# A change to a kernel

A Trainium2 kernel in Tile. Each change is traced through the code before it is run; then its result is given, and at the end why.

## The inputs

From the reference program:

~~~python
kernel_name = 'mk_xattn_ffn_d2_seqx_r4_1a9d7b'
~~~

The reference program's inputs, by name, type and shape:

~~~text
x: float32 [4, 512, 512]
ctx_1024: float32 [4, 512, 256]
L0_xattn_in_proj_w: float32 [512, 256]
L0_xattn_conv_w: float32 [512, 4]
L0_xattn_conv_b: float32 [512]
L0_xattn_x_proj_w: float32 [48, 512]
L0_xattn_dt_proj_w: float32 [512, 16]
L0_xattn_dt_proj_b: float32 [512]
L0_xattn_A_log: float32 [512, 16]
L0_xattn_D: float32 [512]
L0_ffn_gate_weight: float32 [64, 512]
L0_ffn_gate_up_proj: float32 [64, 384, 512]
L0_ffn_down_proj: float32 [64, 512, 192]
L0_ffn_similarity: float32 [64, 64]
L1_xattn_Wq: float32 [512, 2048]
L1_xattn_Wk: float32 [256, 2048]
L1_xattn_Wv: float32 [256, 2048]
L1_xattn_Wo: float32 [2048, 512]
L1_xattn_gq: float32 [128]
L1_xattn_gk: float32 [128]
L1_ffn_w1: float32 [2048, 512]
L1_ffn_w2: float32 [512, 2048]
~~~

## The kernel

This version passes the check below. Parts that the changes do not touch are left out, as marked.

~~~python
from contextlib import ExitStack
import concourse.bass as bass
import concourse.tile as tile
from concourse import mybir
from concourse._compat import with_exitstack
from concourse.masks import make_identity
F32 = mybir.dt.float32
F16 = mybir.dt.float16
BF16 = mybir.dt.bfloat16
I16 = mybir.dt.int16
I32 = mybir.dt.int32
U32 = mybir.dt.uint32
# ... lines 13 to 15 left out
PSUM = bass.MemoryType.PSUM
DRAM = bass.MemoryType.DRAM
P = 128
B, S, DM = 4, 512, 512
NT = B * S // P
NC = DM // P
CTX = 256
EPS = 1e-5
DS, DC, DR = 16, 4, 16
NG = 4
E, TOPK, SEL, FI = 64, 8, 4, 192
# ... lines 27 to 37 left out
H, HD = 16, 128
HG = 4
KEYS_LATE = [(b, h) for b in (2, 3) for h in range(8, H)]
DH = 2048
# ... lines 42 to 98 left out
        self.all = [pool.tile([P, 2, 4], F32, name=f"s_all{i}") for i in range(NT // 2)]
# ... lines 100 to 112 left out
class Gate:
    W = E + SEL
    def __init__(self, cm, x_all, w, dr, const, work, rows, turned, psum, stats):
        self.cm, self.x_all, self.dr, self.stats = cm, x_all, dr, stats
# ... lines 117 to 123 left out
    def norm(self, t):
# ... lines 125 to 127 left out
        nc.scalar.activation(xn, self.x_all[:, t, :], AF.Identity,
                             bias=self.stats.nmr[n][:, i:i + 1],
                             scale=self.stats.rstd[n][:, i:i + 1])
        nc.sync.dma_start(self.dr["xn"][t * P:(t + 1) * P, :], xn)
    def turn(self, t):
        xn = self.s[t]
        pt = self.s[t] = self.turned.tile([P, NC, P], F32, name="g_pt", tag="pt")
        for c in range(NC):
            self.nc.tensor.transpose(pt[:, c, :], xn[:, c * P:(c + 1) * P], self.cm.ident)
    def take(self, t):
        if t % 2 == 0:
            self.s["xT"] = self.work.tile([P, NC, 2, P], F32, name="g_xT")
        self.nc.scalar.copy(self.s["xT"][:, :, t % 2, :], self.s.pop(t))
    def logits(self, t):
        nc, xT = self.nc, self.s.pop("xT")
# ... lines 143 to 175 left out
def ssm_phase(ctx, cm, x_all, w, kv, router_stats):
    tc, nc = cm.tc, cm.nc
    pool = {n: ctx.enter_context(tc.tile_pool(name=f"a_p{n}", bufs=n)) for n in (1, 2, 3, 4, 5)}
    cp = ctx.enter_context(tc.tile_pool(name="a_const", bufs=1))
    small = ctx.enter_context(tc.tile_pool(name="a_small", bufs=2))
    dp = ctx.enter_context(tc.tile_pool(name="a_dram", bufs=1, space=DRAM))
    ps = ctx.enter_context(tc.tile_pool(name="a_ps", bufs=1, space=PSUM))
    py = ctx.enter_context(tc.tile_pool(name="a_py", bufs=1, space=PSUM))
# ... lines 184 to 186 left out
    SL = NC * NP
# ... lines 188 to 213 left out
    for at, rows_ in ((slice(0, DR), slice(0, DR)), (slice(R // 2, R), slice(DR, DR + 2 * DS))):
# ... lines 215 to 257 left out
    def take_conv_0(c):
# ... lines 259 to 264 left out
        nc.scalar.activation(u, pin, AF.Identity, bias=vecs["conv_b"][:, c:c + 1],
                             scale=vecs["conv_w"][:, c, DC - 1:])
# ... lines 267 to 280 left out
    def stats(b, c):
# ... lines 282 to 293 left out
    def silu_gz(b):
        s = st[b]
        for c in range(NC):
            gz = pool[4].tile([P, S], F32, name="gz")
            nc.scalar.activation(gz, x_all[:, b * NC + c, :], AF.Silu, bias=s["nmr"][:, c:c + 1],
                                 scale=s["rstd"][:, c:c + 1])
            s["gz"].append(gz)
        tables(nc)
    def project(b):
# ... lines 303 to 354 left out
    def values(b, n, Wv):
        g, kc = divmod(n, S // P)
        pv = pvs[b, n] = ps.tile([P, HG * HD], F32, name="pv")
        at = slice(kc * P, (kc + 1) * P)
        for k in range(KC):
            nc.tensor.matmul(pv, st[b]["ctx"][:, k, at], Wv[:, k, :], start=k == 0,
                             stop=k == KC - 1)
    def take_values(b, n):
        g, kc = divmod(n, S // P)
        v = pool[2].tile([P, HG * HD], F32, name="v")
        nc.scalar.copy(v, pvs.pop((b, n)))
        nc.sync.dma_start(kv["v"][b, g, :, kc, :], v)
# ... lines 367 to 375 left out
    def decays(q, early=False):
        if q < len(seq) and q not in dAs:
# ... lines 378 to 380 left out
            for j in range(2):
                n = 2 * i + j
                nc.scalar.activation(dAs[q][:, j, :], st[b]["delta"][c], AF.Exp,
                                     scale=negA[:, c, n:n + 1])
    def scan(q):
# ... lines 386 to 389 left out
        dA, dBu = dAs.pop(q), dBus.pop(q)
# ... lines 391 to 395 left out
    def turn_onto(yT, t, first, last):
        for lc in range(NC):
            nc.tensor.matmul(yT[:, lc, :], t[:, lc * P:(lc + 1) * P], cm.ident,
                             is_transpose=True, start=first and lc == 0, stop=last,
                             skip_group_check=True)
    def sums(q):
# ... lines 402 to 406 left out
        hc = hcs.pop(q)
# ... lines 408 to 411 left out
    def direct(b, c):
        st[b]["Du"] = pool[1].tile([P, S], F32, name="Du")
        nc.scalar.activation(st[b]["Du"], st[b]["u"][c], AF.Copy, scale=vecs["D"][:, c:c + 1])
# ... lines 415 to 420 left out
    def take_gate(b, c):
        s = st[b]
        s["gzT"] = pool[1].tile([P, NC, P], F32, name="gzT")
        nc.scalar.copy(s["gzT"], s["pgz"])
    def result(b, c):
        t = pool[1].tile([P, NC, P], F32, name="yg")
        nc.vector.tensor_tensor(t, yTs.pop((b, c)), st[b]["gzT"], ALU.mult)
        xv = x_all[:, b * NC:(b + 1) * NC, c * P:(c + 1) * P]
        nc.gpsimd.tensor_tensor(xv, xv, t, ALU.add)
    def ahead(b, s):
        if s in (6, 11, 16, 21):
            take_conv(b, s // 5 - 1)
        if s in (14, 16, 22, 24):
            stats(b, (14, 16, 22, 24).index(s))
# ... lines 435 to 448 left out
    def ahead_ends(b, s):
        if s in (22, 28):
            decays((b - 1) * SL + s + 2, early=True)
        if 0 < s < 21:
            c, j = divmod(s - 1, 5)
# ... lines 454 to 459 left out
        if s == 23:
            project(b)
# ... lines 462 to 483 left out
    for h, q in ((0, last_q - 8), (HG, last_q + 6), (2 * HG, last_q + 8), (3 * HG, last_q + 16)):
        key_at(q, True, keys.load, h, h + HG, pool[2], "dA")
    def key_steps(q, ends):
        for f, a in key_plan.pop((q, ends), ()):
# ... lines 488 to 498 left out
    project(0)
    take_project(0)
    rows(0, 0)
    for c in range(NC):
        stats(0, c)
# ... lines 504 to 516 left out
    for q, (b, c, i) in enumerate(seq):
        inputs(q + 2)
        ahead_of = b + 1 < B and q % 2 == 0 and q > 0
        if ahead_of:
            take_values(*last)
# ... lines 522 to 549 left out
        if q % 2:
            values((b + 1) % B, q % SL // 2, wvs[q // 8])
        elif q > 0 and not ahead_of:
            take_values(*last)
        last = (b + 1) % B, q % SL // 2
# ... lines 555 to 566 left out
    take_values(*last)
# ... lines 568 to 575 left out
def moe_phase(ctx, cm, x_all, w, kv, dr, router_stats, out):
# ... lines 577 to 580 left out
    keep = ctx.enter_context(tc.tile_pool(name="b_keep", bufs=1))
    dp = ctx.enter_context(tc.tile_pool(name="b_dram", bufs=1, space=DRAM))
    y_dram = dp.tile([ROWS[E], DM], F32, name="y_dram")
    z_dram = dp.tile([NOV * P, DM], F32, name="z_dram")
# ... lines 585 to 592 left out
    late = ctx.enter_context(tc.tile_pool(name="b_late", bufs=1))
    with ExitStack() as es:
        more = es.enter_context(tc.tile_pool(name="b_more", bufs=1))
        keys = Keys(cm, w, kv, cm.k_small, None, None, None)
        with tc.tile_pool(name="e_w", bufs=4) as wp:
            ex = Experts(cm, w, dr, y_dram, r, wp)
            route(cm, x_all, w, dr, router_stats, r, more, late, keys, ex)
            ctx_k = ex.run(tern, more, late, keys, kv)
# ... lines 601 to 604 left out
    with tc.manual_schedule():
        attend(cm, x_all, w, kv, y_dram, r["wk"], r["pos"], tern, late, ctx_k, keys.wk, out)
# ... lines 607 to 612 left out
def combine_slot(cm, pool, x_all, y_dram, wk, pos, t, k):
    nc = cm.nc
    yg = gather(nc, pool, "yg", DM, y_dram[:, :], pos[:, t, k:k + 1])
# ... lines 616 to 618 left out
def route(ctx, cm, x_all, w, dr, router_stats, r, more, late, keys, ex):
    tc, nc = cm.tc, cm.nc
    cp = ctx.enter_context(tc.tile_pool(name="r_const", bufs=1))
    p2 = ctx.enter_context(tc.tile_pool(name="r_p2", bufs=2))
    p3 = ctx.enter_context(tc.tile_pool(name="r_p3", bufs=3))
    ps = ctx.enter_context(tc.tile_pool(name="r_ps", bufs=1, space=PSUM))
# ... lines 625 to 628 left out
    LOW, SL = 11, TOPK
# ... lines 630 to 633 left out
    def iota(shape, name, pattern, mult=0, dtype=I32, long=False):
        t = late.tile(shape, dtype, name=name, tag="hq") if long else cp.tile(shape, dtype, name=name)
        gp.iota(t, pattern=pattern, base=0, channel_multiplier=mult)
        return t
    def cast(t, name, dtype=F32):
        f = c[name] = cp.tile(list(t.shape), dtype, name=name)
        act.copy(f, t)
# ... lines 641 to 650 left out
    def made(name, shape, pattern, mult=0, dtype=F32):
# ... lines 652 to 657 left out
    def lanes():
        c["lanes"] = cp.tile([E, P], F16, name="lanes")
        act.copy(c["lanes"], c["lane"][0:E, :].to_broadcast([E, P]))
# ... lines 661 to 668 left out
    heads = list(range(H // 2, H))
    banks = dict(pk="k", kpss="k")
    def load_keys():
        gp.dma_start(k_ctx, w["ctxT"][:, S:2 * S].rearrange("(k p) s -> p k s", p=P))
        keys.load(H // 2, H, late, "hid", gp)
    keys.row = lambda n: (late.tile([P, S], F32, name="k_kT", tag="hq") if n == "kT" else
# ... lines 675 to 677 left out
    def some_key(pk="k", kpss="g_plT"):
        banks.update(pk=pk, kpss=kpss)
        keys.task(1, heads.pop(0))
    m48 = r["m48"] = more.tile([P, NT, 2, E], F16, name="m48")
    mT = late.tile([E, NT, P], F16, name="mT", tag="Th")
# ... lines 683 to 685 left out
    def count(t):
# ... lines 687 to 690 left out
        h, i = divmod(t, HALF)
# ... lines 692 to 694 left out
    def take_mask(h):
        act.copy(mT[:, h * HALF:(h + 1) * HALF, :], c["mT", h])
# ... lines 697 to 758 left out
        at = slice(h * HALF, (h + 1) * HALF)
# ... lines 760 to 766 left out
        at = slice(h * HALF, (h + 1) * HALF)
        v = p2.tile([P, HALF, TOPK], I32, name="v")
        vec.tensor_scalar(v, top[:, at, :], -1.0, None, ALU.add)
        for out, op, by in ((col, ALU.arith_shift_right, 7), (lin, ALU.bitwise_and, P - 1)):
# ... lines 771 to 773 left out
    def onehots(t):
# ... lines 775 to 784 left out
        act.activation(ot, ol, AF.Copy, scale=c["tok"][:, t:t + 1])
        c["ot", t], c["ob", t] = ot, ob
    def tokens(t):
        if t == 0:
            c["list"] = pt2.tile([P, 3 * E], F32, name="plist", tag="pt")
        ot, ob = c.pop(("ot", t)), c.pop(("ob", t))
# ... lines 791 to 793 left out
    def totals():
        c["tot"] = small_psum([E, E])
        for t in range(NT):
            pe.matmul(c["tot"], c["ones"][:, 0:E], chosen[:, t, :], start=t == 0, stop=t == NT - 1)
    def places():
        d = p2.tile([E, E], F32, name="diag")
        vec.tensor_tensor(d, c["tot"], cm.ident[0:E, 0:E], ALU.mult)
# ... lines 801 to 804 left out
        ks = cp.tile([E, E], F32, name="keys")
        vec.scalar_tensor_tensor(ks, c["tot"], float(E), c["e"][0:E, :], ALU.mult, ALU.subtract)
        vec.tensor_scalar(ks, ks, key, None, ALU.is_gt)
        place = r["place"] = more.tile([E, 1], F32, name="place")
        vec.tensor_reduce(place, ks, AX.X, ALU.add)
        c["at"] = cp.tile([E, E], F16, name="at")
        vec.tensor_scalar(c["at"], c["e"][0:E, :], place, None, ALU.is_equal)
# ... lines 812 to 817 left out
    def to_places():
        ls = cp.tile([P, 3, E], F16, name="ls")
        act.copy(ls, c["list"].rearrange("p (a e) -> p a e", a=3))
# ... lines 821 to 824 left out
        act.copy(lT, pl)
# ... lines 826 to 856 left out
    for t in range(0, NT, 2):
# ... lines 858 to 879 left out
        elif casts:
            cast(*casts.pop(0))
# ... lines 882 to 915 left out
    assert not heads
class Keys:
    KC = CTX // P
    KB = S // P
# ... lines 920 to 924 left out
    def load(self, h0, h1, pool, tag, queue=None):
        t = pool.tile([P, self.KC, (h1 - h0) * HD], F32, name="k_w", tag=tag)
        for h in range(h0, h1, HG):
            cols = slice(h * HD, min(h + HG, h1) * HD)
            (queue or self.nc.sync).dma_start(t[:, :, cols.start - h0 * HD:cols.stop - h0 * HD],
                                   self.w["Wk"][:, cols].rearrange("(k p) e -> p k e", p=P))
        for h in range(h0, h1):
            self.wk[h] = t[:, :, (h - h0) * HD:(h - h0 + 1) * HD]
    def task(self, b, h):
        ctx, at = self.ctx(b)
        pk = self.psum([HD, S], "pk")
# ... lines 936 to 939 left out
    def evict(self):
# ... lines 941 to 943 left out
        sq, kT = self.row("sq"), self.row("kT")
        self.nc.scalar.activation(sq, pk, AF.Square)
        self.nc.scalar.activation(kT, pk, AF.Copy, scale=self.cm.gkq)
        self.nc.sync.dma_start(self.kv["k"][b, h], kT)
        self.pk, self.sq = None, (b * H + h, sq)
    def squares(self):
# ... lines 950 to 952 left out
        pss = self.psum([P, self.KB], "kpss")
        for j in range(self.KB):
# ... lines 955 to 957 left out
    def take(self):
# ... lines 959 to 961 left out
        if self.direct is None:
            ms = self.small.tile([P, self.KB], F32, name="k_ms")
        else:
            ms, self.direct = self.direct[:, 0:self.KB], self.direct[:, self.KB:]
        self.nc.scalar.activation(ms, pss, AF.Copy, bias=EPS, scale=1.0 / HD)
        if self.direct is None:
            self.nc.sync.dma_start(self.kv["ms"][:, i * self.KB:(i + 1) * self.KB], ms)
# ... lines 969 to 975 left out
class Expert:
    def __init__(self, cm, wp, sp, yp, ps, pg, po, w, xn_dram):
        self.cm, self.nc = cm, cm.nc
        self.wp, self.sp, self.yp, self.ps, self.pg, self.po = wp, sp, yp, ps, pg, po
# ... lines 980 to 985 left out
    def load_rows(self, s, toks):
        s["n"] = [t.shape[0] for t in toks]
        s["xg"] = [gather(self.nc, self.wp, f"xg{min(j, 1)}", DM, self.xn_dram[:, :], t)
                   for j, t in enumerate(toks)]
    def load_weights(self, s, widx):
# ... lines 991 to 993 left out
        s["wd"] = gather(nc, self.wp, "wd", 2 * DM, self.w["down"], widx).rearrange(
            "p (j h) -> p j h", j=2)
    def turn_x(self, s, j):
# ... lines 997 to 999 left out
        if j == 0:
            s["xT"] = self.sp.tile([P, NC, 3 * P], F32, name="xT")
        n = s["n"][j]
        pt = self.ps.tile([P, NC, P], F32, name="pt")
        for c in range(NC):
            nc.tensor.transpose(pt[:, c, 0:n], s["xg"][j][0:n, c * P:(c + 1) * P],
                                self.cm.ident[0:n, 0:n])
        out = s["xT"][:, :, j * P:j * P + n]
        (nc.vector.tensor_copy if j == 1 else nc.scalar.copy)(out, pt[:, :, 0:n])
    def gate_up(self, s, m):
# ... lines 1010 to 1016 left out
        for c in range(NC):
            nc.tensor.matmul(pg[:, 0:n], s["wg"][:, c, m * P:(m + 1) * P], s["xT"][:, c, 0:n],
# ... lines 1019 to 1025 left out
        else:
            nc.vector.tensor_tensor(h[:, 0, 0:n], sg[:, 0, 0:n], pg[:, 0:n], ALU.mult)
            nc.scalar.copy(h[0:FL, 1, 0:n], h[FL:, 1, 0:n])
    def down(self, s, outs):
        nc, n, h, wd, W = self.nc, s["n"], s["h"], s["wd"], DM // 2
# ... lines 1031 to 1034 left out
        pos = [self.po.tile([P, DM], F32, name="po") for _ in n]
# ... lines 1036 to 1048 left out
        for j, (m, out) in enumerate(zip(n, outs)):
            yo = self.yp.tile([P, DM], F32, name="yo")
            if narrow and j == 2:
                for (po, at), half, copy in zip(parts, halves,
                                                (nc.scalar.copy, nc.vector.tensor_copy)):
                    y = yo[half.start:half.start + m, 0:W]
                    copy(y, po)
                    nc.sync.dma_start(out[:, at], y)
            else:
                (nc.scalar.copy if j == 1 else nc.vector.tensor_copy)(yo[0:m, :], pos[j][0:m, :])
                nc.sync.dma_start(out, yo[0:m, :])
class Experts:
    def __init__(self, cm, w, dr, y_dram, r, wp):
        self.cm, self.w, self.dr, self.y_dram, self.r, self.wp = cm, w, dr, y_dram, r, wp
        self.st = [{} for _ in range(E)]
# ... lines 1064 to 1072 left out
    def run(self, tern, more, late, keys, kv):
        with ExitStack() as es:
            return self.run_in(es, tern, more, late, keys, kv)
    def run_in(self, ctx, tern, more, late, keys, kv):
        cm, ex, st = self.cm, self.ex, self.st
        tc = cm.tc
        ex.sp = ctx.enter_context(tc.tile_pool(name="e_s", bufs=2))
        ex.yp = ctx.enter_context(tc.tile_pool(name="e_y", bufs=3))
        ex.ps = ctx.enter_context(tc.tile_pool(name="e_ps", bufs=2, space=PSUM))
        ex.pg = ctx.enter_context(tc.tile_pool(name="e_pg", bufs=3, space=PSUM))
        ex.po = ctx.enter_context(tc.tile_pool(name="e_po", bufs=3, space=PSUM))
        tp = ctx.enter_context(tc.tile_pool(name="e_t", bufs=2))
        kp = ctx.enter_context(tc.tile_pool(name="e_k", bufs=1))
        key_list, ctx_k = key_tasks(keys, self.w, kp, late, ex.ps)
        slots, norms = slot_tasks(cm, self.dr, kv, self.r, more, ex.ps)
# ... lines 1088 to 1090 left out
        held = []
# ... lines 1092 to 1094 left out
        for i in range(E + 2):
# ... lines 1096 to 1098 left out
            for m in range(3):
                if 1 <= i <= E:
                    ex.gate_up(st[i - 1], m)
                if m == 0 and held:
                    held.pop()()
                if i < E:
                    ex.turn_x(st[i], m)
            if i >= 2 and key_list:
                key_list.pop(0)()
            if i >= 2:
                ends = list(range(ROWS[i - 2], ROWS[i - 1], P)) + [ROWS[i - 1]]
                ex.down(st[i - 2], [self.y_dram[r0:r1, :] for r0, r1 in zip(ends, ends[1:])])
                while tasks and not held and done < (i - 1) * many / QUOTA:
                    left = tasks.pop(0)()
# ... lines 1113 to 1118 left out
def key_tasks(keys, w, pool, late, ps):
# ... lines 1120 to 1124 left out
    keys.psum = lambda shape, name: ps.tile(shape, F32, name=name, tag="pt")
    keys.ctx = lambda b: (ctx[b], 0)
    def load(b0, h0, b, h):
        if b != b0:
            t = ctx[b] = late.tile([P, CTX // P, S], F32, name="k_ctx",
                                   tag="hq" if b > late_b else "Th")
            nc.sync.dma_start(t, w["ctxT"][:, b * S:(b + 1) * S].rearrange("(k p) s -> p k s",
                                                                           p=P))
        if h // (2 * HG) != h0 // (2 * HG):
            h0 = h // (2 * HG) * 2 * HG
            keys.load(h0, h0 + 2 * HG, late, "hid")
# ... lines 1136 to 1144 left out
def slot_tasks(cm, dr, kv, r, pool, ps):
# ... lines 1146 to 1153 left out
    def rooms():
        place, room, nov = r["place"], r["room"], r["nov"]
        t = pool.tile([E, 1], F32, name="s_t")
        for n, (less, end) in enumerate(LESS):
            out = room if n == 0 else t
            vec.tensor_scalar(out, place, float(end), float(less), ALU.is_lt, ALU.mult)
# ... lines 1160 to 1166 left out
        for n, (less, end) in enumerate(LESS):
            out = first if n == 0 else t
            vec.tensor_scalar(out, place, float(end), float(less), ALU.min, ALU.mult)
# ... lines 1170 to 1178 left out
    def many():
        pp = ps.tile([1, 1], F32, name="pmany", tag="pt")
        pe.matmul(pp, r["nov"], cm.ones[0:E, 0:1], start=True, stop=True)
        vec.tensor_copy(r["many"], pp)
    def row(name):
        d = pool.tile([E, E], F32, name="s_diag")
        vec.tensor_scalar(d, cm.ident[0:E, 0:E], c[name], None, ALU.mult)
        def left():
            pp = ps.tile([P, E], F32, name="prow", tag="pt")
# ... lines 1188 to 1202 left out
    def remap(q):
        at = slice(q * NC, (q + 1) * NC)
        pt = ps.tile([E, NC, P], F32, name="pwT", tag="pt")
        for j in range(NC):
            pe.transpose(pt[:, j, :], wt[:, q * NC + j, :], cm.ident)
        wT = pool.tile([E, NC, P], F32, name="s_wT")
        act.copy(wT, pt)
        def left():
            pw = ps.tile([P, NC, E], F32, name="pw", tag="pt")
            for j in range(NC):
                pe.matmul(pw[:, j, :], wT[:, j, :], r["map"], start=True, stop=True)
            act.copy(wt[:, at, :], pw)
# ... lines 1215 to 1241 left out
    KB = S // P
    late = {b * H + h for b, h in KEYS_LATE}
    cols = []
    for k in range(B * H + 1):
        if k < B * H and k not in late:
            if not cols or cols[-1][1] < k * KB:
                cols.append([k * KB, k * KB])
            cols[-1][1] += KB
    n = sum(c1 - c0 for c0, c1 in cols)
    def key_norms(step):
        if step == 0:
            c["rk"] = pool.tile([P, n], F32, name="krk")
            at = 0
            for c0, c1 in cols:
                nc.sync.dma_start(c["rk"][:, at:at + c1 - c0], kv["ms"][:, c0:c1])
                at += c1 - c0
        elif step == 1:
            rsqrt(nc, pool, c["rk"], c["rk"], "k")
            return lambda: None
        else:
            a0, a1 = (step - 2) * P, min((step - 1) * P, n)
            pt = ps.tile([P, P], F32, name="kpt", tag="pt")
            pe.transpose(pt[0:a1 - a0, :], c["rk"][:, a0:a1], cm.ident)
            rows = pool.tile([P, P], F32, name="krows")
            act.copy(rows[0:a1 - a0, :], pt[0:a1 - a0, :])
# ... lines 1267 to 1280 left out
def rest(ctx, cm, x_all, w, xn_dram, z_dram, r, many):
    tc, nc = cm.tc, cm.nc
    vec, gp = nc.vector, nc.gpsimd
    cp = ctx.enter_context(tc.tile_pool(name="o_const", bufs=1))
    p2 = ctx.enter_context(tc.tile_pool(name="o_p2", bufs=2))
    shape = [P, NT, TOPK]
    def iota(shape, name, pattern, mult=0, dtype=F32):
# ... lines 1288 to 1300 left out
    with tc.tile_pool(name="o_ps", bufs=1, space=PSUM) as ps:
# ... lines 1302 to 1357 left out
        for name, op, by in (("blk", ALU.arith_shift_right, 7), ("lin", ALU.bitwise_and, P - 1)):
# ... lines 1359 to 1382 left out
    zero = cp.tile([P, DM], F32, name="o_zero")
# ... lines 1384 to 1387 left out
    ps = ctx.enter_context(tc.tile_pool(name="o_eps", bufs=1, space=PSUM))
# ... lines 1389 to 1391 left out
        at = wp.tile([P, 2], I32, name="o_at")
# ... lines 1393 to 1400 left out
class Ternary:
# ... lines 1402 to 1408 left out
    def tasks(self, pool, ps):
        cm, nc = self.cm, self.cm.nc
        L = NC * DH // (2 * NC)
        def load(n, c):
# ... lines 1413 to 1416 left out
            else:
                k = L // DM
# ... lines 1419 to 1422 left out
        loads = [(n, c) for n in range(2) for _ in range(2) for c in range(2 * NC)]
        ready = []
        def fetch():
            if loads:
                ready.append(load(*loads.pop(0)))
        def add(n, c):
            nc.vector.tensor_reduce(self.part[n][:, c:c + 1], ready.pop(0), AX.X, ALU.add,
                                    apply_absolute_value=True)
            fetch()
        def mean(n):
            one = pool.tile([P, 1], F32, name="wone")
            nc.vector.tensor_reduce(one, self.part[n], AX.X, ALU.add)
            def left():
                pm = ps.tile([P, 1], F32, name="pm", tag="pt")
                nc.tensor.matmul(pm, cm.ones, one, start=True, stop=True)
                nc.vector.tensor_scalar(self.mean[n], pm, 1.0 / (DM * DH), EPS, ALU.mult, ALU.max)
                nc.vector.reciprocal(self.ws[n], self.mean[n])
            return left
        def round_(n, c):
            t = ready.pop(0)
            nc.vector.tensor_scalar(t, t, self.ws[n], 1.0, ALU.mult, ALU.min)
            nc.vector.tensor_scalar(t, t, -1.0, MAGIC, ALU.max, ALU.add)
            nc.scalar.activation(self.out[n][:, c * L:(c + 1) * L], t, AF.Copy, bias=-MAGIC)
# ... lines 1446 to 1452 left out
def quantize(nc, out, t, scale):
    nc.vector.tensor_scalar(t, t, scale, MAGIC, ALU.mult, ALU.add)
    nc.gpsimd.tensor_scalar(out, t, -MAGIC, 1.0, ALU.add, ALU.mult)
@with_exitstack
def attend(ctx, cm, x_all, w, kv, y_dram, wk, pos, tern, late, ctx_k, wk_k, out):
    tc, nc = cm.tc, cm.nc
    pool = {n: ctx.enter_context(tc.tile_pool(name=f"c_p{n}", bufs=n)) for n in (1, 2, 3, 4, 7)}
    small = ctx.enter_context(tc.tile_pool(name="c_small", bufs=3))
    pmm = ctx.enter_context(tc.tile_pool(name="c_pmm", bufs=3, space=PSUM))
    psc = ctx.enter_context(tc.tile_pool(name="c_psc", bufs=2, space=PSUM))
    ptr = ctx.enter_context(tc.tile_pool(name="c_ptr", bufs=2, space=PSUM))
    pav = ctx.enter_context(tc.tile_pool(name="c_pav", bufs=1, space=PSUM))
    W4 = HG * HD
    KB = S // P
    NG4 = H // HG
    half = pool[1].tile([P, HG], F32, name="half")
    nc.vector.memset(half, -0.5)
    groups = [(b, g) for b in range(B) for g in range(NG4)]
    heads = [(b, g, h) for b, g in groups for h in range(HG)]
    xnTs, st = {}, {}
    ks, vs, eTs, oTs, es = {}, {}, {}, {}, {}
    rows = [(t, k) for t in range(NT) for k in range(TOPK)]
    ygs = []
    def fetch(n, into=None):
        for _ in range(n):
            t, k = rows.pop(0)
            yg = pool[4].tile([P, DM], F32, name="yg") if into is None else into
# ... lines 1480 to 1483 left out
    def add(n):
        for _ in range(n):
            yg, t, k = ygs.pop(0)
            nc.vector.scalar_tensor_tensor(x_all[:, t, :], yg, wk[:, t, k:k + 1], x_all[:, t, :],
                                           ALU.mult, ALU.add)
    def stats(t, name):
# ... lines 1490 to 1498 left out
    def normed(t, name):
        mv, rstd = st.pop((name, t))
        xn = st[name, t] = pool[1].tile([P, DM], F32, name=f"xn_{name}")
        nc.vector.tensor_scalar(xn, x_all[:, t, :], mv[:, 0:1], rstd, ALU.subtract, ALU.mult)
        return xn
    def turn_x(t):
        xn = st.pop(("c", t))
        pt = ptr.tile([P, NC, P], F32, name="pt")
        for c in range(NC):
            nc.tensor.transpose(pt[:, c, :], xn[:, c * P:(c + 1) * P], cm.ident)
        xnTs[t] = pool[4].tile([P, NC, P], F32, name="xnT")
        nc.scalar.copy(xnTs[t], pt)
    def load_q(j):
        if j < len(groups):
            b, g = groups[j]
            s = st[b, g] = {}
            s["Wq"] = pool[2].tile([P, NC, W4], F32, name="Wq")
            nc.sync.dma_start(s["Wq"], w["Wq"][:, g * W4:(g + 1) * W4].rearrange(
# ... lines 1517 to 1523 stand in the diff
        if n < len(heads):
# ... lines 1525 to 1537 stand in the diff
            nc.gpsimd.tensor_tensor(kT, kT, rk, ALU.mult)
            ks[n] = kT
    def queries(b, g, i):
        s = st[b, g]
        pq = pmm.tile([P, HG, HD], F32, name="pq", tag="pmm")
        for c in range(NC):
            nc.tensor.matmul(pq.rearrange("p h d -> p (h d)"), xnTs[b * NC + i][:, c, :],
                             s["Wq"][:, c, :], start=c == 0, stop=c == NC - 1)
        sq = pool[1].tile([P, HG, HD], F32, name="sq")
        nc.scalar.activation(sq, pq, AF.Square)
        s["q"] = pq, sq
    def norm_q(b, g):
        pq, sq = st[b, g]["q"]
        ms = small.tile([P, HG], F32, name="qms")
        nc.vector.tensor_reduce(ms, sq, AX.X, ALU.add)
        rq = small.tile([P, HG], F32, name="rq")
        nc.gpsimd.tensor_scalar(ms, ms, 1.0 / HD, EPS, ALU.mult, ALU.add)
        nc.gpsimd.tensor_tensor(rq, ms, half, ALU.pow)
        st[b, g]["q"] = pq, rq
    def scale_q(b, g):
        pq, rq = st[b, g]["q"]
        qn = st[b, g]["q"] = pool[1].tile([P, HG, HD], F32, name="qn")
        nc.vector.tensor_tensor(qn, pq, rq.unsqueeze(2).to_broadcast([P, HG, HD]), ALU.mult)
    def turn_q(b, g, i):
        s = st[b, g]
        if i == 0:
            s["qT"] = pool[2].tile([HD, HG, S], F32, name="qT")
        qn = s.pop("q")
        pt = ptr.tile([P, HG, P], F32, name="pqt", tag="pt")
        for h in range(HG):
            nc.tensor.transpose(pt[:, h, :], qn[:, h, :], cm.ident)
        nc.scalar.copy(s["qT"][:, :, i * P:(i + 1) * P], pt)
    def scores(n, i):
        b, g, h = heads[n]
        pscore = psc.tile([P, S], F32, name="psc")
        nc.tensor.matmul(pscore, st[b, g]["qT"][:, h, i * P:(i + 1) * P], ks[n],
                         start=True, stop=True)
        mx = small.tile([P, 1], F32, name="mx")
        nc.vector.tensor_reduce(mx, pscore, AX.X, ALU.max, negate=True)
        e = pool[3].tile([P, S], F32, name="e")
        tot = small.tile([P, 1], F32, name="tot")
        nc.scalar.activation(e, pscore, AF.Exp, bias=mx, accum_out=tot)
        es[n, i] = e, tot
# ... lines 1581 to 1602 stand in the diff
        for h in range(HG):
            nc.tensor.matmul(px, oTs[j * HG + h][:, i * P:(i + 1) * P], st[b, g]["Wo"][:, h, :],
                             start=h == 0, stop=h == HG - 1)
        st["px", i] = px
    def take_projected(j, i):
        xv = x_all[:, groups[j][0] * NC + i, :]
        nc.vector.tensor_tensor(xv, xv, st.pop(("px", i)), ALU.add)
    NH = DH // P
    CH = 512
    w1 = tern.out[0].rearrange("p (c o) -> p c o", c=NC)
    w2 = tern.out[1].rearrange("p (k o) -> p k o", k=NH)
    ff = {}
    def scales(mx, wm, name):
        nc.vector.tensor_scalar(mx, mx, EPS, None, ALU.max)
        sc = small.tile([P, 1], F32, name=f"sc{name}")
        nc.vector.reciprocal(sc, mx)
        nc.vector.tensor_scalar(sc, sc, 127.0, None, ALU.mult)
        de = small.tile([P, 1], F32, name=f"de{name}")
        nc.vector.tensor_scalar(de, mx, 1.0 / 127.0, wm, ALU.mult, ALU.mult)
        return sc, de
    def turn_b(qT, q, n, name):
        pt = ptr.tile([P, n, P], BF16, name=f"pt{name}", tag="pt")
        for c in range(n):
            nc.tensor.transpose(pt[:, c, :], q[:, c * P:(c + 1) * P], tern.identb)
        nc.scalar.copy(qT, pt)
    def ffn_x(t):
        xn = normed(t, "d")
        mx = small.tile([P, 1], F32, name="mxa")
        nc.vector.tensor_reduce(mx, xn, AX.X, ALU.max, apply_absolute_value=True)
# ... lines 1632 to 1643 stand in the diff
        if half == 0:
            de, xT = ff.pop(t)
            turn = t >= NT - NC and t % 2
            hid = (pool[1] if turn else late).tile([P, DH], F32, name="hid",
                                                   tag="eT" if turn else "hid")
            ff[t] = hid, small.tile([P, DH // CH], F32, name="hmx")
            ff["up", t] = de, xT
        de, xT = ff["up", t]
        hid = ff[t][0]
        for n in range(2 * half, 2 * half + 2):
            ph = pmm.tile([P, CH], F32, name="ph", tag="pmm")
            for c in range(NC):
                nc.tensor.matmul(ph, xT[:, c, :], w1[:, c, n * CH:(n + 1) * CH],
                                 start=c == 0, stop=c == NC - 1)
            nc.scalar.activation(hid[:, n * CH:(n + 1) * CH], ph, AF.Gelu, scale=de)
    def ffn_max(t, n):
        hid, hmx = ff[t]
        nc.vector.tensor_reduce(hmx[:, n:n + 1], hid[:, n * CH:(n + 1) * CH], AX.X, ALU.max,
                                apply_absolute_value=True)
    def ffn_h(t):
        hid, hmx = ff.pop(t)
# ... lines 1665 to 1667 left out
        hq = (pool[2] if turn else late).tile([P, DH], BF16, name="hq", tag="qT" if turn else "hq")
        ff[t] = hid, hq, *scales(mx, tern.mean[1], "b")
    def ffn_hq(t, n):
        hid, hq, sc, de = ff[t]
        at = slice(n * CH, (n + 1) * CH)
        quantize(nc, hq[:, at], hid[:, at], sc)
    def ffn_hT(t, n):
        hid, hq, sc, de = ff[t]
        if n == 0:
            ff["hT"] = late.tile([P, NH, P], BF16, name="Th")
        turn_b(ff["hT"][:, n * 8:(n + 1) * 8, :], hq[:, n * 8 * P:(n + 1) * 8 * P], 8, "h")
    def ffn_down(t, half):
        if half == 0:
            ff["po", t] = pmm.tile([P, DM], F32, name="pf", tag="pmm")
        po, hT = ff["po", t], ff["hT"]
        for c in range(half * NH // 2, (half + 1) * NH // 2):
            nc.tensor.matmul(po, hT[:, c, :], w2[:, c, :], start=c == 0, stop=c == NH - 1)
    def ffn_y(t):
        *_, de = ff.pop(t)
        po = ff.pop(("po", t))
        y = ff[t] = pool[1].tile([P, DM], F32, name="y", tag="sq" if t >= NT - NC else "xn_d")
        nc.vector.scalar_tensor_tensor(y, po, de, x_all[:, t, :], ALU.mult, ALU.add)
    def store(t):
        nc.sync.dma_start(out[t * P:(t + 1) * P, :], ff.pop(t))
    front, back = {}, {}
# ... lines 1693 to 1698 stand in the diff
        if j < last and j > 0:
            after = groups[j + 1]
            put(front, u + 1, queries, *after, h)
            put(back, u + 2, norm_q, *after)
# ... lines 1703 to 1715 stand in the diff
                if 0 <= 3 * (at - 2) + k < NC * TOPK:
                    put(back, u + k, add, 1)
            if 0 <= 3 * (at - 1) < NC * TOPK:
                put(back, u + 2, fetch, min(3, NC * TOPK - 3 * (at - 1)))
            if at >= 11 and at < 15:
                t = (b + 1) * NC + at - 11
                put(back, u + 1, stats, t, "c")
# ... lines 1723 to 1746 stand in the diff
    n_ms = len(KEYS_LATE) * KB
    ms = pool[1].tile([P, n_ms], F32, name="k_ms")
    inside = [False]
    def key_row(n):
        if not inside[0]:
            return pool[7].tile([P, S], F32, name=f"k_{n}", tag="oT")
        return (late.tile([P, S], F32, name="k_kT", tag="Th") if n == "kT" else
                pool[1].tile([P, S], F32, name="k_sq", tag="xn_d"))
    def key_bank(shape, name):
        if name == "kpss":
            return pav.tile(shape, F32, name=name, tag="po")
        return (pmm.tile(shape, F32, name=name, tag="pmm") if inside[0] else
                psc.tile(shape, F32, name=name, tag="psc"))
    keys = Keys(cm, w, kv, small, key_row, key_bank,
                lambda b: (ctx_k[b], 0), direct=ms)
    keys.wk = wk_k
# ... lines 1763 to 1768 stand in the diff
    GAP, FLIGHT = 1.25, 3.5
    wide = pool[1].tile([P, KB, S], F32, name="yg_first", tag="eT")
    for n in range(NC * TOPK):
        later(n * GAP, fetch, 1, wide[:, n - KB] if KB <= n < 2 * KB else None)
        later(n * GAP + FLIGHT, add, 1)
    for i in range(NC):
        end = (i + 1) * TOPK * GAP + FLIGHT
        later(end, stats, i, "c")
        later(end + 2.5, normed, i, "c")
        later(end + 3, turn_x, i)
        for g, t in ((0, end + 4), (1, end + 9)):
            later(t, queries, 0, g, i)
            later(t + 5.5, norm_q, 0, g)
            later(t + 8, scale_q, 0, g)
            later(t + 8.5, turn_q, 0, g, i)
        later(end + 14, scores, 0, i)
        if i < KB - 1:
            later(end + 18, weights, 0, i)
# ... lines 1787 to 1793 stand in the diff
        keys.squares()
        keys.evict()
        keys.take()
    def last_keys():
        rsqrt(nc, small, ms, ms, "late")
        pr = ptr.tile([n_ms, P], F32, name="pkr", tag="pt")
        nc.tensor.transpose(pr, ms, cm.ident)
        rows = pool[1].tile([n_ms, P], F32, name="k_rows", tag="xn_d")
        nc.scalar.copy(rows, pr)
        for b in (2, 3):
            at = (b * H + first) * KB
            nc.sync.dma_start(kv["r"][at:at + n_ms // 2, :],
                              rows[(b - 2) * n_ms // 2:(b - 1) * n_ms // 2, :])
    for i in range(H // 2):
        later(2.6 * i if i < 7 else 22, some_keys, *KEYS_LATE[i])
    later(26, keys.squares)
    later(26.5, keys.take)
    for *_, f, a in sorted(steps, key=lambda x: x[:2]):
        f(*a)
# ... lines 1813 to 1818 stand in the diff
        put(front, u, keys.task, *KEYS_LATE[H // 2 + i])
        put(back, u, keys.evict)
        put(front, u + 1, keys.squares)
        put(back, u + 1, keys.take)
    put(back, KB * (H // 2 + 1) + 4, last_keys)
    for u in range(KB, len(heads) * KB + 2):
# ... lines 1825 to 1841 stand in the diff
    t0 = (B - 1) * NC
    def first(i):
        take_projected(last, i)
        stats(t0 + i, "d")
    for i in range(2):
        project(last, i, psc, "psc")
    for i in range(2):
        first(i)
    ffn_x(t0)
    ffn_xq(t0)
    ffn_xT(t0)
    for i in range(NC + 1):
        t = t0 + i
        if i < NC:
            ffn_up(t, 0)
            ffn_up(t, 1)
        if i > 0:
            ffn_hT(t - 1, 0)
            ffn_hT(t - 1, 1)
        if i + 2 < NC:
            project(last, i + 2, psc, "psc")
        if i > 0:
            ffn_down(t - 1, 0)
            ffn_down(t - 1, 1)
        if i + 1 < NC:
            ffn_x(t + 1)
            ffn_xq(t + 1)
            ffn_xT(t + 1)
        if i < NC:
            for k in range(4):
                ffn_max(t, k)
            ffn_h(t)
            for k in range(4):
                ffn_hq(t, k)
        if i > 0:
            ffn_y(t - 1)
            store(t - 1)
# ... lines 1879 to 1881 left out
def whole(ctx, tc, io):
    nc = tc.nc
    keep = ctx.enter_context(tc.tile_pool(name="keep", bufs=1))
    x_all = keep.tile([P, NT, DM], F32, name="x_all")
    cm = Common(tc, keep)
    dp = ctx.enter_context(tc.tile_pool(name="kv", bufs=1, space=DRAM))
    kv = dict(v=dp.tile([B, H // HG, P, S // P, HG * HD], F32, name="v_dram"),
              k=dp.tile([B, H, HD, S], F32, name="k_dram"),
              ms=dp.tile([P, B * H * (S // P)], F32, name="ms_dram"),
              r=dp.tile([B * H * (S // P), P], F32, name="r_dram"))
    dr = dict(xn=dp.tile([B * S, DM], F32, name="xn_dram"),
              z=dp.tile([NT, P, 3, Gate.W], F32, name="z_dram"))
    cm.k_small = ctx.enter_context(tc.tile_pool(name="k_small", bufs=2))
    stats = Stats(cm, x_all, keep, cm.k_small)
    moe_phase(cm, x_all, io, kv, dr, stats, io["out"])
def kernel(**inputs):
# ... lines 1898 to 1907 left out
    arrays = {
        "x": get("x").reshape(B * S, DM),
# ... lines 1910 to 1916 left out
        "dt_proj_b": get(a + "dt_proj_b").reshape(1, DM),
# ... lines 1918 to 1923 left out
        .reshape(E * P, 2 * DM),
        "similarity": get(f + "similarity"),
        "Wq": get(c + "Wq"),
        "Wk": get(c + "Wk"),
        "Wv": get(c + "Wv"),
        "Wo": get(c + "Wo"),
        "gq": get(c + "gq").reshape(HD, 1),
        "gk": get(c + "gk").reshape(HD, 1),
# ... lines 1932 to 1938 left out
    io["out"] = nc.dram_tensor("out", (B * S, DM), F32, kind="ExternalOutput").ap()
# ... lines 1940 to 1942 left out
    return r.results[0]["out"].reshape(B, S, DM)
~~~

## The check

Each version is built for the chip and then run in the instruction-level simulator with its race detector on. The run must end, and the outputs must be finite and agree with the reference within bounds. A version can fail by a data race, a semaphore race, a deadlock, NaN or inf, wrong values, a read of memory that it has not written, or a refusal by the build. The simulator fills memory that was never written with NaN and refuses most reads of bytes that still belong to an earlier tile. Tile gives a tile its slot at its first write; tiles of one tag take their slots in the order in which the code first writes them, while other ready work may be reordered; a deadlock over slots is found when the kernel is built. The race detector takes semaphore waits and drains, with what follows from them, as order. Queue order serves between TensorE's matmuls and transposes, except in the row-tile case below; on another engine it does not order a compute instruction's write after an earlier compute instruction's read, whatever the distance. It also counts as data races, when nothing orders them, two engines on one PSUM bank and 32-partition quadrant, reads included; two matmuls from different row tiles of one tiling mode into one bank and quadrant; and two Pool instructions in which different Q7 cores both read or both write the same 16 partitions, the cores being counted from each operand's start partition. A wait on an engine's compute instruction covers its earlier compute instructions. Most reads of SBUF or PSUM bytes last written under another tensor's name are refused, padding included.

## Change 1, to the kernel above

~~~diff
--- before.py
+++ after.py
@@ -1517,7 +1517,9 @@
                 "(c p) e -> p c e", p=P))
     def load_o(b, g):
         s = st[b, g]
-        s["Wo"] = pool[2].tile([P, HG, DM], F32, name="Wo")
+        end = (b, g) == groups[-1]
+        s["Wo"] = (pool[2].tile([P, HG, DM], F32, name="Wo", tag="Wq") if end else
+                   pool[1].tile([P, HG, DM], F32, name="Wo"))
         nc.sync.dma_start(s["Wo"], w["Wo"][g * W4:(g + 1) * W4, :].rearrange("(h p) e -> p h e",
                                                                              p=P))
     def load_kv(n):
@@ -1525,13 +1527,20 @@
             b, g, h = heads[n]
             kT = pool[3].tile([HD, S], F32, name="kT")
             nc.sync.dma_start(kT, kv["k"][b, g * HG + h])
-            rk = pool[2].tile([HD, S], F32, name="rk")
+            ks[n] = kT
+    def load_r(n):
+        if n < len(heads):
+            b, g, h = heads[n]
+            rk = pool[1].tile([HD, S], F32, name="rk")
             first = (b * H + g * HG + h) * KB
             r = kv["r"][first:first + KB, :].rearrange("n p -> (n p)")
             nc.sync.dma_start(rk, r.unsqueeze(0).to_broadcast([HD, S]))
-            vs[n] = pool[4].tile([P, KB, HD], F32, name="v")
+            ks[n] = ks[n], rk
+    def load_v(n):
+        if n < len(heads):
+            b, g, h = heads[n]
+            vs[n] = pool[2].tile([P, KB, HD], F32, name="v")
             nc.sync.dma_start(vs[n], kv["v"][b, g, :, :, h * HD:(h + 1) * HD])
-            ks[n] = kT, rk
     def norm_k(n):
         if n < len(heads):
             kT, rk = ks[n]
@@ -1581,22 +1590,49 @@
     def weights(n, i):
         e, tot = es[n, i]
         nc.vector.reciprocal(tot, tot)
-        nc.vector.tensor_scalar(e, e, tot, None, ALU.mult)
+        nc.scalar.activation(e, e, AF.Copy, scale=tot)
+    Q = 32
+    NQ = P // Q
+    by_tensor = {0, len(heads) - 1}
+    moved = {}
+    def values_tile(n):
+        eTs[n] = pool[1].tile([P, NQ, KB, S // NQ], F32, name="eT")
     def turn(n, i):
+        if n not in by_tensor:
+            return
         if i == 0:
-            eTs[n] = pool[1].tile([P, KB, S], F32, name="eT")
+            values_tile(n)
         e, _ = es.pop((n, i))
         pt = ptr.tile([P, KB, P], F32, name="pet", tag="pt")
         for kc in range(KB):
             nc.tensor.transpose(pt[:, kc, :], e[:, kc * P:(kc + 1) * P], cm.ident)
-        nc.scalar.copy(eTs[n][:, :, i * P:(i + 1) * P], pt)
+        out = eTs[n].rearrange("p a k (i c) -> p a k i c", c=Q)[:, :, :, i, :]
+        nc.scalar.copy(out, pt.rearrange("p k (a c) -> p a k c", c=Q))
+    def turn_blocks(n, i):
+        if n in by_tensor:
+            return
+        if i == 0:
+            moved[n] = pool[2].tile([P, NQ, KB, KB, Q], F32, name="eB")
+        e, _ = es.pop((n, i))
+        nc.vector.transpose(moved[n][:, :, :, i, :], e.rearrange("p (k b r) -> p b k r", b=NQ, r=Q))
+    def move_blocks(n):
+        if n in by_tensor:
+            return
+        values_tile(n)
+        t = moved.pop(n).rearrange("p b k i c -> p b (k i c)")
+        eT = eTs[n].rearrange("p a k q -> p a (k q)")
+        for b in range(NQ):
+            for a in range(NQ):
+                nc.sync.dma_start(eT[b * Q:(b + 1) * Q, a, :], t[a * Q:(a + 1) * Q, b, :])
     def values(n):
         po = pav.tile([HD, S], F32, name="po")
         eT, v = eTs.pop(n), vs.pop(n)
         for kc in range(KB):
-            nc.tensor.matmul(po, v[:, kc, :], eT[:, kc, :], start=kc == 0, stop=kc == KB - 1)
+            nc.tensor.matmul(po.rearrange("d (a q) -> d a q", a=NQ), v[:, kc, :], eT[:, :, kc, :],
+                             start=kc == 0, stop=kc == KB - 1)
         oTs[n] = pool[7].tile([HD, S], F32, name="oT")
-        nc.scalar.copy(oTs[n], po)
+        nc.scalar.copy(oTs[n].rearrange("d (i a c) -> d a i c", a=NQ, c=Q),
+                       po.rearrange("d (a i c) -> d a i c", a=NQ, c=Q))
     def project(j, i, pool=pmm, tag="pmm"):
         b, g = groups[j]
         px = pool.tile([P, DM], F32, name="px", tag=tag)
@@ -1632,12 +1668,12 @@
         ff[t] = scales(mx, tern.mean[0], "a")
     def ffn_xq(t):
         sc, de = ff.pop(t)
-        xq = pool[1].tile([P, DM], BF16, name="xq")
+        xq = late.tile([P, DM], BF16, name="xq", tag="hq")
         quantize(nc, xq, st.pop(("d", t)), sc)
         ff[t] = de, xq
     def ffn_xT(t):
         de, xq = ff.pop(t)
-        xT = pool[1].tile([P, NC, P], BF16, name="Tx")
+        xT = late.tile([P, NC, P], BF16, name="Tx", tag="Th")
         turn_b(xT, xq, NC, "x")
         ff[t] = de, xT
     def ffn_up(t, half):
@@ -1693,6 +1729,7 @@
     def put(where, u, f, *a):
         where.setdefault(u, []).append((f, *a))
     last = len(groups) - 1
+    LATER = 2
     for n, (b, g, h) in enumerate(heads):
         j = n // HG
         u = n * KB
@@ -1703,13 +1740,18 @@
             put(back, u + 3, scale_q, *after)
             put(front, u + 4, turn_q, *after, h)
         if j > 0:
-            put(front, u + 4, project, j - 1, h)
-            put(back, u + 5, take_projected, j - 1, h)
+            put(front, u + 4 + LATER, project, j - 1, h)
+            put(back, u + 5 + LATER, take_projected, j - 1, h)
         if h == 0:
             put(back, u, load_q, j + 2)
+        if j == last and h == 0:
             put(back, u + 1, load_o, b, g)
+        if 0 < j < last and h == HG - 1:
+            put(back, u + 5 + LATER, load_o, b, g)
+        put(back, u + 2, norm_k, n + 2)
         put(back, u + 3, load_kv, n + 3)
-        put(back, u + 3, norm_k, n + 2)
+        put(back, u + 3, load_r, n + 3)
+        put(back, u + 2, load_v, n)
         at = n % H
         if b + 1 < B:
             for k in range(3):
@@ -1723,24 +1765,24 @@
                 put(back, u + 3, normed, t, "c")
                 put(front, u + 4, turn_x, t)
         if b > 0 and h == 1:
-            t = (b - 1) * NC + g
-            put(back, u + 2, stats, t, "d")
-            put(back, u + 4, ffn_x, t)
-            put(back, u + 5, ffn_xq, t)
-            put(front, u + 6, ffn_xT, t)
-            put(front, u + 7, ffn_up, t, 0)
-            put(front, u + 11, ffn_up, t, 1)
+            t, v = (b - 1) * NC + g, u + LATER
+            put(back, v + 2, stats, t, "d")
+            put(back, v + 4, ffn_x, t)
+            put(back, v + 5, ffn_xq, t)
+            put(front, v + 6, ffn_xT, t)
+            put(front, v + 7, ffn_up, t, 0)
+            put(front, v + 11, ffn_up, t, 1)
             for k, at in enumerate((8, 9, 12, 12)):
-                put(back, u + at, ffn_max, t, k)
-            put(back, u + 12, ffn_h, t)
+                put(back, v + at, ffn_max, t, k)
+            put(back, v + 12, ffn_h, t)
             for k in range(4):
-                put(back, u + 13 + k // 2, ffn_hq, t, k)
-            put(front, u + 14, ffn_hT, t, 0)
-            put(front, u + 15, ffn_hT, t, 1)
-            put(front, u + 15, ffn_down, t, 0)
-            put(front, u + 19, ffn_down, t, 1)
-            put(back, u + 20, ffn_y, t)
-            put(back, u + 21, store, t)
+                put(back, v + 13 + k // 2, ffn_hq, t, k)
+            put(front, v + 14, ffn_hT, t, 0)
+            put(front, v + 15, ffn_hT, t, 1)
+            put(front, v + 15, ffn_down, t, 0)
+            put(front, v + 19, ffn_down, t, 1)
+            put(back, v + 20, ffn_y, t)
+            put(back, v + 21, store, t)
     def do(where, u):
         for f, *a in where.pop(u, []):
             f(*a)
@@ -1763,6 +1805,7 @@
     first = KEYS_LATE[0][1]
     load_q(0)
     load_kv(0)
+    load_v(0)
     steps = []
     def later(time, f, *a):
         steps.append((time, len(steps), f, a))
@@ -1787,7 +1830,8 @@
         if i < KB - 2:
             later(end + 19, turn, 0, i)
     for f, n, time in ((load_q, 1, 6), (load_kv, 1, 12), (load_kv, 2, 18),
-                       (norm_k, 0, 20.5), (norm_k, 1, 30.5), (norm_k, 2, 40.5)):
+                       (load_r, 0, 0), (norm_k, 0, 20.5), (load_r, 1, 20.5), (norm_k, 1, 30.5),
+                       (load_r, 2, 30.5), (norm_k, 2, 40.5)):
         later(time, f, n)
     def some_keys(b, h):
         keys.task(b, h)
@@ -1813,6 +1857,7 @@
     load_q(2)
     load_o(0, 0)
     load_kv(3)
+    load_r(3)
     inside[0] = True
     for i in range(H // 2):
         u = KB * (i + 1) + 3
@@ -1825,17 +1870,22 @@
         n, i = divmod(u, KB)
         if n < len(heads):
             scores(n, i)
-        if i == 2:
-            values(n - 1)
+        if u == KB + 2:
+            values(0)
+        if i == 0 and n > 2:
+            values(n - 2)
         turn(*divmod(u - 2, KB))
         do(front, u)
+        turn_blocks(*divmod(u - 2, KB))
         if n < len(heads):
             weights(*divmod(u - 1, KB))
+        if i == 1 and n > 1:
+            move_blocks(n - 1)
         do(back, u)
         if u == len(heads) * KB:
             weights(*divmod(u - 1, KB))
     values(len(heads) - 1)
-    for u in range(u + 1, u + 10):
+    for u in range(u + 1, u + 10 + LATER):
         do(front, u)
         do(back, u)
     assert not front
~~~

### Trace

1. The diff, hunk by hunk.
 - `load_o`: `Wo` moves from `pool[2]` to `pool[1]`; the last group uses tag `Wq` of `pool[2]`.
 - `load_kv` splits into `load_kv`, `load_r` (`rk`, 2 to 1 slots) and `load_v` (`v`, 4 to 2 slots).
 - `weights` multiplies on ScalarE instead of VectorE.
 - `eT` becomes `[P, 4, 4, 128]`, one slot. Heads 0 and 63 turn through TensorE; the others use `vector.transpose` into `eB` (two slots), then 16 DMAs.
 - `values` and the `oT` copy use permuted views.
 - `xq` and `Tx` move to `late`, tags `hq` and `Th`.
 - Plan: `project`, `take_projected` and the ffn steps run 2 later; loads are re-placed; `values(n - 2)` runs at `i == 0`; the tail range is 2 longer.

2. Space. Per partition the changes free 8 KiB (`Wo`), 2 KiB (`rk`), 4 KiB (`v`), 1 KiB (`xq`) and 1 KiB (`Tx`): 16384 bytes. `eB` adds 2 x 8192 = 16384 bytes. The net is zero, and `eT` stays at 8192 bytes.

3. Does the block transpose put keys and queries where `values` expects them? For row block a, `moved[32a + r, b, k, i, c]` holds `e` of query 32a + c and key 128k + 32b + r. The DMA writes partition 32b + r, column `[a, (k i c)]`. So `eT[key, a, k, (i c)]` is query 128i + 32a + c. The TensorE path writes `[:, a, k, i, c]` from `pt[p, k, (a c)]`, the same layout. The copy from `po` as (a i c) into `oT` as (i a c) restores query order. The Trainium skill describes the DVE transpose as 32x32 blocks, which suits this layout. Values agree, and all bytes of both tiles are written.

4. Are the engine operands legal? The in-place ScalarE Copy with a `[P,1]` scale takes SBUF operands. The matmul output is 512 fp32 columns, one bank. Each DMA reads one 32-partition slice through dim 0 and writes another. Nothing here breaks a rule.

5. `rk`, one slot. `norm_k(n+2)` stands at back 4n+2, and `load_r(n+3)` follows at 4n+3. In the first part, `load_r 0` at 0, `norm_k 0` and then `load_r 1` at 20.5, `norm_k 1` and then `load_r 2` at 30.5, `norm_k 2` at 40.5, then `load_r(3)`. Each read precedes the next write in code order, and `ks[n]` is paired before its `norm_k`.

6. `v`, two slots. `load_v(n)` is at back 4n+2 and `values(n-2)` at 4n. For n=3: values(1) at 12, load at 14. For n=63: values(61) at 252, load at 254. `load_v(0)` is explicit. `kT`: `load_kv(n+3)` at back 4n+3 follows `scores(n, 3)` in that step. Closed.

7. `Wo`, one slot. For j=1 the load is at 16+19=35, while project(0, 3) reads the older tile at 28+6=34. For j=14 the load is at 243, after project(13, 3) at 242. The last `Wo` takes a `Wq` slot at 241; the queries of group 15 ended at 237. Closed.

8. `late` tags. In the loop `xq` is written at v+5 and read at v+6, and `hq` is written from v+13; `Tx` is read until v+11 and `hT` is written at v+14. The next token is 16 later, at v+21 and v+22, after `ffn_down` at v+19. In the tail, `ffn_up(t)` reads `Tx` before `ffn_hT(t-1)` takes `Th`, and `ffn_xT(t+1)` comes after `ffn_down(t-1)`. The last `store` is at 244+2+21=267, inside 258..268.

9. `eT`, one slot: is each tile read before its successor's first write? Start: turn(0, 3) at u=5, values(0) at 6, `move_blocks(1)` at 9. Middle: `move_blocks(1)` at 9, values(1) at 12, `move_blocks(2)` at 13, values(2) at 16. Both hold, and `eB` holds too: its blocks finish at 4n+5 and the DMAs come in the same step.

10. The end of the same tag. `move_blocks(62)` is at u=253 and fills tile 62. Its reader is `if i == 0 and n > 2: values(n - 2)` with n=64, so u=256. Head 63 is in `by_tensor`, so `turn(*divmod(u - 2, KB))` calls turn(63, 0) at u=254. It calls `values_tile(63)`, and `nc.scalar.copy(out, ...)` makes that tile's first write. At that point tile 62 holds the only slot, and its readers come two steps later. The old code had `values(n - 1)` at `i == 2`, immediately before the turn.

11. Can TensorE get to values(62) while that ScalarE copy waits? The two `ptr` slots and two `psc` slots would permit it. Following the queues in code order: ScalarE at 254 has exp(63, 2), the copy of turn(63, 0), then `weights(63, 1)`, which this change put on ScalarE. TensorE at 255 has turn(63, 1), whose transposes read `e` after `weights(63, 1)`; at 256 it has values(62). So the copy waits for values(62), which stands behind the transposes, which wait for the scaling, which stands behind the copy. That is a cycle. The Trainium skill gives ScalarE a strict FIFO queue and says TensorE's matmuls stay in program order.

12. Could reordering break the cycle? Moving `weights(63, 1)` ahead of the copy, or values(62) ahead of the transposes, would. The attend phase stands under `with tc.manual_schedule():`, which points to code order being kept; its definition is not printed. In a purely code-ordered walk, slot 62 is not released when tile 63 first needs it.

13. Weighing. Values, space and the other tags close. The single `eT` slot at heads 62 and 63 does not: the first write of tile 63 precedes the last read of tile 62, and in engine order the waits are circular. The forecast is a deadlock over slots, found at the build; only reordering within the manual schedule would avoid it.

Verdict before the run: it deadlocks (chance of passing: 20 in 100).

### Result

The version deadlocked.

~~~text
DeadlockException: Deadlock detected!
Tile eT_21135 (needed by I-21141, InstTensorCopy from kernel.py::1610) is waiting for a slot of tag 'eT' (without tag= or offset=, a tile's tag is its name) of pool 'c_p1' (bufs=1); all of that tag's slots are held by eT_21111.
If the tiles on a line above must be live at the same time, raise bufs= for their tag or give some of them another tag.
  line 1990, in kernel: with tile.TileContext(nc) as tc:
~~~

## Trying a fix

Step 10 found it: eT_21135, needed by I-21141 at kernel.py::1610, the copy in `turn`, is head 63's tile; eT_21111 is head 62's. `values(62)` must precede that copy at u=254. Similarly, `values(63)` precedes `project(14, 3)`, now at 258, despite `oT`'s seven slots.

~~~diff
--- before.py
+++ after.py
@@ -1873,6 +1873,8 @@
         if u == KB + 2:
             values(0)
-        if i == 0 and n > 2:
+        if i == 0 and 2 < n < len(heads):
             values(n - 2)
+        if u == len(heads) * KB - 2:
+            values(len(heads) - 2)
         turn(*divmod(u - 2, KB))
         do(front, u)
@@ -1885,4 +1887,5 @@
         if u == len(heads) * KB:
             weights(*divmod(u - 1, KB))
+    do(front, u + 1)
     values(len(heads) - 1)
     for u in range(u + 1, u + 10 + LATER):
~~~

Head 62's DMAs are issued at 253, its `v` at 250, and `po` is copied out at 252, so `values(62)` at 254 waits only on earlier work and frees `eT` before `turn(63, 0)`. Running front 258 first frees head 56's `oT` before head 63's. No space is added. The remaining risk is a fault hidden until now, in the permuted views or the block transpose; a pass is likely. Chance of passing: 80 in 100.

The patched version passed the check.

The run confirms that reading head 62's tile at u = 254 cures the fault; the patched version was not run on a chip. It gives up two of the three steps between head 62's DMAs and `values(62)`, and places `project(14, 3)` ahead of `values(63)`. That second hunk was not tested alone, so no run shows that `oT` needed it.

## Why change 1 failed

The deciding rule is Tile's slot rule: a tile takes its slot at its first write, as the check states, and the slot is free only after the earlier tile's last use. Before the change, `values(n - 1)` at `i == 2` stood ahead of `turn` in the same step, so each reader preceded the next head's first write, head 63's included.

On a chip. The build stops while the instructions are being ordered, so no program exists and nothing reaches a chip.

The trace in hindsight. The forecast was right. Step 10 decided it, and step 11 closed the cycle; both hold.

Step 12 rested on the meaning of `tc.manual_schedule()`, which is not printed, and left open whether reordering might break the cycle; the result settles that it did not. The net of zero bytes in step 2 recounts correctly. The trace did not count `oT` against the later `project`: `values(63)` asks for an eighth tile of seven slots before `project(14, 3)` at 258 is traced. By the trace's own test of code order, the sentence in step 13 that the other tags close was therefore not shown for `oT`. The patched version reorders these two.

The pass of the patched version also shows that the doubts closed in steps 3 to 9 hold no fault the check finds.

To carry over. When a change delays the last use of a tile in a tag of k slots, or brings a first write forward, compare that last use with the first write of the tile k later, also at the start, at the end and wherever a tile is filled by another path. In straight code, last use first in code order settles it; the other order, if all of that tag's slots are held at the first write, needs an argument that the last use can be scheduled while the first write waits.
